# Splitting the first x chunk load into four row-tile DMAs, with per-tile squaring and tile-major first transposes

A Trainium2 kernel in raw Bass, reviewed for correctness before it was run.

## The reference

~~~python
import numpy as np
import jax
import jax.numpy as jnp
def _softmax(x, axis=-1):
    return jax.nn.softmax(x, axis=axis)
def _gelu(x):
    return jax.nn.gelu(x, approximate=True)
def _silu(x):
    return jax.nn.silu(x)
def _sigmoid(x):
    return jax.nn.sigmoid(x)
def _layernorm(x, axis=-1, eps=1e-05):
    m = jnp.mean(x, axis=axis, keepdims=True)
    v = jnp.var(x, axis=axis, keepdims=True)
    return (x - m) / jnp.sqrt(v + eps)
def _scatter_add(tgt, idx, src, axis=0):
    return tgt.at[idx].add(src)
def _segment_sum(src, seg, n):
    return jax.ops.segment_sum(src, seg, n)
kernel_name = 'mk_cond_seq_d2_seqx_r2_607cf9'
def setup_inputs(seed: int=0):
    np.random.seed(seed)
    _w = jnp.asarray
    def _rec_inputs():
        import jax
        import jax.numpy as jnp
        _rk = jax.random.key(seed)
        x = -0.0003929 + 0.9999 * jax.random.normal(jax.random.fold_in(_rk, 1), (4, 1024, 512), jnp.float32)
        _lenS = 1024 - jax.random.randint(jax.random.fold_in(_rk, 7), (4,), 0, max(1, 1024 // 4) + 1, jnp.int32)
        _lenS2 = 1024 - jax.random.randint(jax.random.fold_in(_rk, 8), (4,), 0, max(1, 1024 // 4) + 1, jnp.int32)
        cond_256 = -0.0209273 + 1.04763 * jax.random.normal(jax.random.fold_in(_rk, 11), (4, 128), jnp.float32)
        return (x, cond_256)
    x, cond_256 = _rec_inputs()
    def _L0_cond_setup():
        import jax, jax.numpy as jnp
        import numpy as np
        EPS = 1e-06
        def act_quant(x):
            scale = 127.0 / jnp.clip(jnp.max(jnp.abs(x), axis=-1, keepdims=True), 1e-05, None)
            return jnp.clip(jnp.round(x * scale), -128.0, 127.0) / scale
        def weight_quant(w):
            scale = 1.0 / jnp.clip(jnp.mean(jnp.abs(w)), 1e-05, None)
            return jnp.clip(jnp.round(w * scale), -1.0, 1.0) / scale
        key = jax.random.key(seed)
        k0, k1, k2, k3, k4 = jax.random.split(key, 5)
        B, S, D, FF, C = (4, 2048, 512, 2048, 128)
        return {'x': jax.random.normal(k0, (B, S, D), jnp.float32), 'cond': jax.random.normal(k1, (B, C), jnp.float32), 'norm_w': jax.random.normal(k2, (D, C), jnp.float32) * 0.02, 'up_w': jax.random.normal(k3, (2 * FF, D), jnp.float32) * 0.02, 'down_w': jax.random.normal(k4, (D, FF), jnp.float32) * 0.02}
    _L0_cond_all = _L0_cond_setup()
    _L0_cond_in = {k: v for k, v in _L0_cond_all.items() if k in ('norm_w', 'up_w', 'down_w')}
    del _L0_cond_all
    def _L1_cond_setup():
        import jax, jax.numpy as jnp
        import numpy as np
        DIM = 512
        BN = 128
        H = 128
        DELTA_SCALE = 0.1
        key = jax.random.key(seed)
        ks = jax.random.split(key, 10)
        B, L = (16, 1024)
        def init(k, shape, fan_in):
            bound = 1.0 / np.sqrt(fan_in)
            return jax.random.uniform(k, shape, jnp.float32, -bound, bound)
        return {'x': jax.random.normal(ks[0], (B, L, DIM), jnp.float32), 'h_lang': jax.random.normal(ks[1], (B, H), jnp.float32), 'Wd': init(ks[2], (BN, DIM), DIM), 'bd': init(ks[3], (BN,), DIM), 'Wu': init(ks[4], (DIM, BN), BN), 'bu': init(ks[5], (DIM,), BN), 'Wdd': init(ks[6], (BN * DIM, H), H), 'bdd': init(ks[7], (BN * DIM,), H), 'Wdu': init(ks[8], (DIM * BN, H), H), 'bdu': init(ks[9], (DIM * BN,), H)}
    _L1_cond_all = _L1_cond_setup()
    _L1_cond_in = {k: v for k, v in _L1_cond_all.items() if k in ('Wd', 'bd', 'Wu', 'bu', 'Wdd', 'bdd', 'Wdu', 'bdu')}
    del _L1_cond_all
    return {'x': x, 'cond_256': cond_256, 'L0_cond_norm_w': _L0_cond_in['norm_w'], 'L0_cond_up_w': _L0_cond_in['up_w'], 'L0_cond_down_w': _L0_cond_in['down_w'], 'L1_cond_Wd': _L1_cond_in['Wd'], 'L1_cond_bd': _L1_cond_in['bd'], 'L1_cond_Wu': _L1_cond_in['Wu'], 'L1_cond_bu': _L1_cond_in['bu'], 'L1_cond_Wdd': _L1_cond_in['Wdd'], 'L1_cond_bdd': _L1_cond_in['bdd'], 'L1_cond_Wdu': _L1_cond_in['Wdu'], 'L1_cond_bdu': _L1_cond_in['bdu']}
def reference(x, cond_256, L0_cond_norm_w, L0_cond_up_w, L0_cond_down_w, L1_cond_Wd, L1_cond_bd, L1_cond_Wu, L1_cond_bu, L1_cond_Wdd, L1_cond_bdd, L1_cond_Wdu, L1_cond_bdu):
    import jax
    import jax.numpy as jnp
    def _L0_cond_ref(x, cond, norm_w, up_w, down_w):
        import jax, jax.numpy as jnp
        import numpy as np
        EPS = 1e-06
        def act_quant(x):
            scale = 127.0 / jnp.clip(jnp.max(jnp.abs(x), axis=-1, keepdims=True), 1e-05, None)
            return jnp.clip(jnp.round(x * scale), -128.0, 127.0) / scale
        def weight_quant(w):
            scale = 1.0 / jnp.clip(jnp.mean(jnp.abs(w)), 1e-05, None)
            return jnp.clip(jnp.round(w * scale), -1.0, 1.0) / scale
        scale = cond @ norm_w.T + 1.0
        ms = jnp.mean(x * x, axis=-1, keepdims=True)
        h = x * (scale[:, None, :] * jax.lax.rsqrt(ms + EPS))
        u = h @ up_w.T
        val, gate = jnp.split(u, 2, axis=-1)
        h = val * jax.nn.gelu(gate, approximate=False)
        hq = h + jax.lax.stop_gradient(act_quant(h) - h)
        wq = down_w + jax.lax.stop_gradient(weight_quant(down_w) - down_w)
        y = hq @ wq.T
        return y + x
    def _L1_cond_ref(x, h_lang, Wd, bd, Wu, bu, Wdd, bdd, Wdu, bdu):
        import jax, jax.numpy as jnp
        import numpy as np
        DIM = 512
        BN = 128
        H = 128
        DELTA_SCALE = 0.1
        B, L, D = x.shape
        dWd = ((h_lang @ Wdd.T + bdd) * DELTA_SCALE).reshape(B, BN, D)
        dWu = ((h_lang @ Wdu.T + bdu) * DELTA_SCALE).reshape(B, D, BN)
        Wd_b = Wd + dWd
        Wu_b = Wu + dWu
        down = jax.nn.relu(jnp.einsum('bld,bnd->bln', x, Wd_b) + bd)
        up = jnp.einsum('bln,bdn->bld', down, Wu_b) + bu
        return x + up
    x = _L0_cond_ref(x, cond_256, L0_cond_norm_w, L0_cond_up_w, L0_cond_down_w)
    x = _L1_cond_ref(x, cond_256, L1_cond_Wd, L1_cond_bd, L1_cond_Wu, L1_cond_bu, L1_cond_Wdd, L1_cond_bdd, L1_cond_Wdu, L1_cond_bdu)
    return x
_drawn_inputs = setup_inputs
def setup_inputs(seed=0):
    import zlib
    import numpy as np
    out = dict(_drawn_inputs(seed))
    spreads = {}
    factors = {'L1_cond_bd': 5.009}
    for name, (base, spread) in spreads.items():
        noise = np.random.default_rng([zlib.crc32(name.encode()), seed]).standard_normal(out[name].shape)
        drawn = base * np.exp(spread * noise) if base else spread * noise
        out[name] = jnp.asarray(drawn.astype(out[name].dtype))
    for name, factor in factors.items():
        out[name] = (out[name] * factor).astype(out[name].dtype)
    return out
~~~

## The kernel before

This version passed the check below.

Parts that the change does not touch are left out, as marked.

~~~python
from contextlib import ExitStack
import concourse.bass as bass
from concourse import mybir
F32 = mybir.dt.float32
F16 = mybir.dt.float16
BF16 = mybir.dt.bfloat16
I32 = mybir.dt.int32
ALU = mybir.AluOpType
ACT = mybir.ActivationFunctionType
AX = mybir.AxisListType
RMAX = bass.bass_isa.ReduceOp.max
P = 128
ROUND = 1.5 * 2.0 ** 23
DELTA_SCALE = 0.1
EPS = 1e-6
COND_BITS = 14
X_BITS = 9
W_BITS = 14
def conditioned_block(nc, x, cond, norm_w, up_w, down_w, Wd, bd, Wu, bu, Wdd, bdd, Wdu, bdu, out):
    NB, L, D = x.shape
    C = cond.shape[1]
    FF = down_w.shape[1]
    BN = Wd.shape[0]
    N = NB * L
    CH = 512
    NCH = N // CH
    TT = CH // P
    KD = D // P
    FT = FF // P
    HB = C // 32
    HALF = CH // 2
    assert C == P and BN == P and D == CH and L == 2 * CH and NB == 4 and FT == 16 and TT == 4 and KD == 4
    xt = x.rearrange("b l d -> (b l) d")
    ot = out.rearrange("b l d -> (b l) d")
    x1_dram = nc.dram_tensor("x1_scratch", (N, D), F32, kind="Internal").ap()
    def rows(ap, c):
        return ap[bass.ds(c * CH, CH), :].rearrange("(t p) d -> p t d", p=P)
    with ExitStack() as ctx:
        def sb(name, shape, dt):
            return ctx.enter_context(nc.sbuf_tensor(name, shape, dt))
        def sem(name):
            return ctx.enter_context(nc.semaphore(name))
# ... lines 43 to 55 left out
        xl = x_halves[:, :, 1]
        xn = sb("xn", [P, TT, D], F32)
        xr = sb("xr", [P, 2, D], F32)
        g = sb("g", [P, 2, CH], F32)
# ... lines 60 to 65 left out
        dsum = sb("dsum", [P, 16, 16], F32)
        identf = sb("identf", [P, P], F32)
        identb = sb("identb", [P, P], BF16)
        ones = sb("ones", [P, P], F32)
# ... lines 70 to 99 left out
        bank = [ctx.enter_context(nc.psum_tensor(f"bank{i}", [P, 512], F32)) for i in range(8)]
        GATE, VAL = [bank[0], bank[1]], [bank[2], bank[3]]
        Y, HY, TA, TB = bank[4:8]
# ... lines 103 to 114 left out
        def w_bank(jj):
            return (GATE[1], VAL[1]) if jj == 1 else (Y, TB)
        def x_bank(c, k):
            return (TA, GATE[0], VAL[0], HY)[k] if isinstance(c, int) and c < 0 else TA
        x1_buf = [xn, x_split[:, 0, :].rearrange("p (t d) -> p t d", t=TT)]
        x1T = w_hi_reg[:, 0:2 * KD * CH].rearrange("p (a k t) -> p a k t", a=2, k=KD)
        out_buf = w_hi_reg[:, 2 * KD * CH:].rearrange("p (a t d) -> p a t d", a=2, t=TT)
# ... lines 122 to 140 left out
        piece_biased, piece_quant, mean_step, cond_abs_done, base_done, gelu_loaded = (sem(n) for n in (
            "piece_biased", "piece_quant", "mean_step", "cond_abs_done", "base_done", "gelu_loaded"))
        x_in, x_squared, ms_done, x_rstd, x_scaled = sem("x_in"), sem("x_squared"), sem("ms_done"), sem("x_rstd"), sem("x_scaled")
        ta_full, ta_freed, x_hi_done = sem("ta_full"), sem("ta_freed"), sem("x_hi_done")
        gate_full, val_full, gelu_done, h_done, abs_done, max_done = (sem(n) for n in (
            "gate_full", "val_full", "gelu_done", "h_done", "abs_done", "max_done"))
        absrun_turned, max_read, scale_step, s_turned, s_bc_done = (sem(n) for n in (
            "absrun_turned", "max_read", "scale_step", "s_turned", "s_bc_done"))
        h_scaled, q_done = sem("h_scaled"), sem("q_done")
        nat_in = [sem(f"nat_in{i}") for i in range(2)]
        nat_turned, nat_split, nat_split_rest, delta_mm, delta_sum, delta_read, delta_out = (sem(n) for n in (
            "nat_turned", "nat_split", "nat_split_rest", "delta_mm", "delta_sum", "delta_read", "delta_out"))
        xr_in = [sem(f"xr_in{i}") for i in range(2)]
        x1_out = [sem(f"x1_out{i}") for i in range(2)]
        y_full, y_done = sem("y_full"), sem("y_done")
        bu_in, bd_in = sem("bu_in"), sem("bd_in")
        x1_in = [sem(f"x1_in{i}") for i in range(2)]
        x1_turned, x1T_done = sem("x1_turned"), sem("x1T_done")
        round_added, q_done_act = sem("round_added"), sem("q_done_act")
        wd_copied, x1_biased, down_full, relu_done, up_full, up_done = (sem(n) for n in (
            "wd_copied", "x1_biased", "down_full", "relu_done", "up_full", "up_done"))
        out_done = [sem(f"out_done{i}") for i in range(2)]
        TA_BASE = KD
        TA_MEAN = TA_BASE + 2 + KD - 1
        TA_PIECE = TA_MEAN + 2
        TA0 = TA_PIECE + FT // 2
        def squares_in(c, j):
            return [t for t, a in enumerate((0, 0, 1, 1) if is_first(c) else (2, 3, 4, 5)) if a == j]
        def scalings_in(c, j):
            return [t for t, a in enumerate((2, 2, 3, 3) if is_first(c) else (7, 7, 8, 8)) if a == j]
        def turn_in(c, j):
            k = j - (4 if is_first(c) else 10)
            return [k] if 0 <= k < KD else []
        def mean_slot(c):
            return 1 if is_first(c) else 5
        def is_first(c):
            return isinstance(c, int) and c == 0
        def ta_x(c, k):
            if isinstance(c, int) and c < 0:
                return k
            if is_first(c):
                return TA_BASE + 2 + k + (k == KD - 1)
            return TA0 + KD * (c - 1) + k
        block = ctx.enter_context(nc.Block())
        def chunks(eng, run):
            run(0, 0, 0)
            with eng.Fori(0, NCH // 2 - 1) as i:
                run(2 * i + 1, 1, i + 1)
                run(2 * i + 2, 0, i + 1)
            run(NCH - 1, 1, None)
        @block.sync
        def _(sp):
            def load_x(c):
                if not is_first(c):
                    sp.wait_ge(ta_full, ta_x(c - 2, KD - 1) + 1)
                sp.dma_start(xn[:, :, :], rows(xt, c)).then_inc(x_in, 16)
            def load_up(jj):
                if jj >= 3:
                    sp.wait_ge(w_turned, 2 * (jj - 2))
                for i in range(2):
                    r = (jj + FT * i) * P
                    sp.dma_start(upn(jj, i), up_w[r:r + P, :]).then_inc(upn_in[jj % 3], 16)
            def load_rows(dt):
                if dt == 3:
                    sp.wait_ge(rows_summed, 4)
                sp.dma_start(down_rows(dt), down_w[dt * P:(dt + 1) * P, :]).then_inc(rows_in, 16)
            def load_pieces(i):
                for p in (2 * i, 2 * i + 1):
                    if i == 0 and p == 0:
                        sp.wait_ge(ta_full, TA_BASE + 2)
                    if i > 0:
                        sp.wait_ge(piece_quant, 4 * (i - 1) + 3 + p % 2)
                    dt, fb = p // 4, p % 4
                    sp.dma_start(piece(p), down_w[dt * P:(dt + 1) * P, fb * 512:(fb + 1) * 512]).then_inc(piece_in[p % 2], 16)
            def load_nat(c, j, stored=None):
                i = j // 2
                if j % 2 == 0:
                    src = Wdd[bass.ds((4 * c + i // 2) * 4 * D, 4 * D), :].rearrange(
                        "(q k r e) h -> k q r (e h)", q=4, k=KD, e=4)
                    for kk in range(2):
                        if kk == 1 and stored is not None:
                            sp.wait_ge(*stored)
                        sp.dma_start(nat[:, 0, kk, :], src[2 * (i % 2) + kk]).then_inc(nat_in[0], 16)
                else:
                    src = Wdu[bass.ds((FT * c + 2 * i) * 4 * BN, 2 * 4 * BN), :].rearrange(
                        "(a p e) h -> p a (e h)", a=2, e=4)
                    sp.dma_start(nat[:, 1, :, :], src).then_inc(nat_in[1], 16)
            def load_xr(c, t):
                if t >= 2:
                    sp.wait_ge(x1_out[t % 2], 16 * (2 * c + 1))
                sp.dma_start(xr[:, t % 2, :], xt[bass.ds(c * CH + t * P, P), :]).then_inc(xr_in[t % 2], 16)
            def store_x1(c, t):
                sp.wait_ge(y_done, TT * c + t + 1)
                sp.dma_start(x1_dram[bass.ds(c * CH + t * P, P), :], xr[:, t % 2, :]).then_inc(x1_out[t % 2], 16)
            def load_x1(c, par):
                sp.dma_start(x1_buf[par][:, :, :], rows(x1_dram, c)).then_inc(x1_in[par], 16)
            def load_next_x1(c, par):
                sp.wait_ge(x1_biased, TT * (c + 1))
                load_x1(c + 2, par)
            def store_out(c, par):
                sp.wait_ge(up_done, TT * (c + 1))
                sp.dma_start(rows(ot, c), out_buf[:, par, :, :]).then_inc(out_done[par], 16)
            def run(c, par, b):
                first, last = is_first(c), b is None
                for j in range(FT):
                    if first and j < FT - 4:
                        load_up(j + 4)
                    if not last and not first and j == 1:
                        load_x(c + 1)
                    if last and j == 4:
                        sp.wait_ge(ta_full, ta_x(c - 1, KD - 1) + 1)
                        load_x1(0, 0)
                        sp.wait_ge(val_full, FT * c)
                        load_x1(1, 1)
                    if not (last and j >= FT - 3):
                        sp.wait_ge(nat_turned, FT * c + j + 2)
                        if j < FT - 3:
                            load_nat(c, j + 3)
                        else:
                            stored = {FT - 3: (x1_out[0], 32 * c), FT - 1: (x1_out[1], 32 * c)}.get(j)
                            load_nat(c + 1, j + 3 - FT, None if first else stored)
                    if first and j == 4:
                        load_rows(3)
                        load_pieces(0)
                    if first and 7 <= j < 14:
                        load_pieces(j - 6)
                    if not first:
                        if j in (7, 8):
                            load_xr(c - 1, j - 7)
                        if 10 <= j < 10 + TT:
                            store_x1(c - 1, j - 10)
                        if j in (11, 12):
                            load_xr(c - 1, j - 9)
            sp.dma_start(cond_rows[:, :], cond).then_inc(cond_in, 16)
            sp.dma_start(g[:, 0, :].rearrange("p (k c) -> p k c", k=KD),
                         norm_w.rearrange("(k p) c -> p k c", p=P)).then_inc(small_in, 16)
            load_x(0)
            load_up(0)
            load_up(1)
            load_nat(0, 0)
            load_up(2)
            load_nat(0, 1)
            load_rows(0)
            sp.dma_start(base[0], Wd).then_inc(base_in, 16)
            sp.wait_ge(cond_turned, 1)
            sp.dma_start(base[1], bdd.rearrange("(n d) -> n d", d=D)).then_inc(base_in, 16)
            sp.dma_start(base[2].rearrange("p (k n) -> p k n", k=KD),
                         Wu.rearrange("(k p) n -> p k n", p=P)).then_inc(base_in, 16)
            sp.dma_start(base[3].rearrange("p (k n) -> p k n", k=KD),
                         bdu.rearrange("(k p n) -> p k n", p=P, n=BN)).then_inc(base_in, 16)
            with nc.allow_non_contiguous_dma(reason="128 words, once"):
                sp.dma_start(bdc[:, :], bd.rearrange("(n a) -> n a", a=1)).then_inc(bd_in, 16)
            load_rows(1)
            load_rows(2)
            load_up(3)
            sp.wait_ge(nat_turned, 1)
            load_nat(0, 2)
            load_x(1)
            chunks(sp, run)
            c = NCH - 1
            for t in range(2):
                sp.wait_ge(x1_out[t], 32 * c)
                load_xr(c, t)
            sp.wait_ge(nat_turned, FT * NCH - 1)
            sp.dma_start(bu_bc, bu.rearrange("(a d) -> a d", a=1).to_broadcast([P, D])).then_inc(bu_in, 16)
            for par in range(2):
                load_next_x1(par, par)
            for par in range(2):
                store_out(par, par)
            for t in range(TT):
                store_x1(c, t)
                if t < 2:
                    load_xr(c, t + 2)
            for i in range(2):
                sp.wait_ge(x1_out[i], 16 * 2 * NCH)
            with sp.Fori(1, NB - 1) as b:
                for par in range(2):
                    load_next_x1(2 * b + par, par)
                    store_out(2 * b + par, par)
            store_out(NCH - 2, 0)
            for t in range(TT):
                sp.wait_ge(up_done, TT * (NCH - 1) + t + 1)
                sp.dma_start(ot[(NCH - 1) * CH + t * P:(NCH - 1) * CH + (t + 1) * P, :], out_buf[:, 1, t, :]).then_inc(out_done[1], 16)
            for par in range(2):
                sp.wait_ge(out_done[par], 16 * (NCH // 2 + (TT - 1) * par))
        @block.gpsimd
        def _(pool):
            pool.memset(identf[:, :], 0.0).then_inc(ident_ready, 1)
            pool.memset(identb[:, :], 0.0).then_inc(ident_ready, 1)
            pool.wait_ge(ident_ready, 2)
            for m in (identf, identb):
                pool.affine_select(out=m[:, :], in_=m[:, :], compare_op=ALU.not_equal, fill=1.0, base=0,
                                   pattern=[[-1, P]], channel_multiplier=1).then_inc(ident_ready, 1)
# ... lines 334 to 337 left out
            def norm_x(n):
                pool.wait_ge(ms_done, n + 1)
                pool.tensor_tensor(rstd[:, :], ss[:, :], mhalf[:, :], ALU.pow).then_inc(x_rstd, 1)
            def split_nat(c, j):
                ty, n = j % 2, FT * c + j
                pool.wait_ge(nat_turned, n + 1)
                if not (is_first(c) and j == 0):
                    pool.wait_ge(delta_mm, n)
                t, r = (x.rearrange("p k a m -> p (k a m)") for x in (natT[:, ty, :, :, :], nat_r))
                pool.tensor_tensor(r, t, leading(t), ALU.subtract).then_inc(nat_split, 1)
                pool.wait_ge(nat_split, 2 * n + 1)
                r, b3 = (x[:, 0, :, :].rearrange("p a m -> p (a m)") for x in (nat_r, nat_b3))
                pool.tensor_tensor(b3, r, leading(r), ALU.subtract).then_inc(nat_split, 1)
                if is_first(c):
                    r, b3 = (x[:, 1, :, :].rearrange("p a m -> p (a m)") for x in (nat_r, nat_b3))
                    pool.tensor_tensor(b3, r, leading(r), ALU.subtract).then_inc(nat_split_rest, 1)
            def run(c, par, b):
                first, last = is_first(c), b is None
                for j in range(FT):
                    if j == mean_slot(c) + 1 and not last:
                        norm_x(c + 1)
                    if j < FT - 1:
                        split_nat(c, j + 1)
                    elif not last:
                        split_nat(c + 1, 0)
            pool.wait_ge(setup_dve, 3)
            pool.wait_ge(cond_abs_done, 2)
            pool.partition_all_reduce(allmax[:, :], absmax[:, :], P, RMAX).then_inc(setup_pool, 1)
            norm_x(0)
            split_nat(0, 0)
            chunks(pool, run)
            pool.wait_ge(delta_out, 4 * NCH)
            pool.wait_ge(bu_in, 16)
            def batch(b):
                if not is_first(b):
                    pool.wait_ge(down_full, 2 * b)
                pool.tensor_copy(wd_now,
                                 wd_all[:, :, bass.ds(b, 1), :].rearrange("p k b n -> p k (b n)")).then_inc(wd_copied, 1)
                for par in range(2):
                    c = 2 * b + par
                    pool.wait_ge(x1_turned, KD * (c + 1))
                    if not is_first(b):
                        pool.wait_ge(out_done[par], 16 * b)
                    for t in range(TT):
                        pool.tensor_tensor(out_buf[:, par, t, :], x1_buf[par][:, t, :], bu_bc,
                                           ALU.add).then_inc(x1_biased, 1)
            batch(0)
            with pool.Fori(1, NB) as b:
                batch(b)
        @block.scalar
        def _(act):
            def square_x(n, par, t):
                if t == 0:
                    act.wait_ge(x_in, 16 * (n + 1))
                    if not is_first(n):
                        act.wait_ge(x_rstd, n)
                act.activation(xl[:, par, t, :].bitcast(BF16), xn[:, t, :], ACT.Square, accum_out=ss[:, t:t + 1]).then_inc(x_squared, 1)
            def scale_x(n, t):
                if t == 0:
                    act.wait_ge(x_rstd, n + 1)
                act.activation(xn[:, t, :], xn[:, t, :], ACT.Copy, scale=rstd[:, t:t + 1]).then_inc(x_scaled, 1)
            def x_hi(c, par, k):
                if k == 0:
                    act.wait_ge(sc_copied, c + 2)
                act.wait_ge(ta_full, ta_x(c, k) + 1)
                act.activation(xh[:, par, k, :], x_bank(c, k)[:, :], ACT.Copy, scale=sc_now[:, k:k + 1]).then_inc(x_hi_done, 1)
            def w_square(jj):
                act.wait_ge(upn_in[jj % 3], 32 * (jj // 3 + 1))
                for i in range(2):
                    m = 2 * jj + i
                    if m > 0:
                        act.wait_ge(w_squared, m)
                    act.activation(xr[:, 1, :], upn(jj, i), ACT.Square, accum_out=wss[:, m:m + 1]).then_inc(w_squared, 1)
            def w_hi_half(jj):
                for i in range(2):
                    m, ft = 2 * jj + i, jj + FT * i
                    act.wait_ge(w_turned, m + 1)
                    act.activation(w_hi[:, :, ft * P:(ft + 1) * P],
                                   w_bank(jj)[i][:, :].rearrange("p (k f) -> p k f", k=KD), ACT.Copy).then_inc(w_hi_done, 1)
            def copy_pieces(i):
                dt, f0 = i // 2, 8 * (i % 2)
                act.wait_ge(ta_full, TA_PIECE + i + 1)
                act.activation(wqT[:, f0:f0 + 8, dt * P:(dt + 1) * P],
                               TA[:, :].bitcast(BF16).rearrange("p (f d) -> p f d", f=8), ACT.Copy).then_inc(ta_freed, 1)
            def copy_scales(c):
                act.wait_ge(s_turned, c + 1)
                act.activation(s_bc[:, :], TB[:, :], ACT.Copy).then_inc(s_bc_done, 1)
            def run(c, par, b):
                first, last = is_first(c), b is None
                for j in range(FT):
                    n = FT * c + j
                    act.wait_ge(gate_full, n + 1)
                    if first:
                        act.wait_ge(desc_done, max(1, j - 1))
                    if not (first and j < 2):
                        act.wait_ge(max_done, n - 1)
                    act.activation(g[:, j % 2, :], GATE[j % 2][:, :], ACT.Gelu,
                                   scale=desc[:, 2 * j + 1:2 * j + 2]).then_inc(gelu_done, 1)
                    if first and j + 2 < FT:
                        w_hi_half(j + 2)
                    if first and j + 3 < FT:
                        w_square(j + 3)
                    if not first and j == 0:
                        copy_scales(c - 1)
                    act.wait_ge(h_done, n + 1)
                    act.activation(g[:, j % 2, :], h[:, j, :], ACT.Abs).then_inc(abs_done, 1)
                    if not last:
# ... lines 445 to 463 left out
            act.wait_ge(ident_ready, 3)
            act.activation(dummy[:, :], identf[:, 0:1], ACT.Gelu).then_inc(gelu_loaded, 1)
            act.wait_ge(setup_pe, 1)
            act.activation(g[:, 1, :], GATE[0][:, :], ACT.Copy).then_inc(setup_act, 1)
# ... lines 468 to 517 left out
        def _(dve):
# ... lines 519 to 550 left out
            def x_lo(c, par, k):
# ... lines 552 to 554 left out
                dve.wait_ge(x_hi_done, KD * n + k + 1)
                dve.scalar_tensor_tensor(xl[:, par, k, :], x_bank(c, k)[:, :], sc_now[:, k:k + 1], xh[:, par, k, :],
                                         ALU.mult, ALU.subtract).then_inc(ta_freed, 1)
            def finish_max(c):
# ... lines 559 to 575 left out
            def quant_pieces(i):
# ... lines 577 to 579 left out
                if i > 0:
                    dve.wait_ge(ta_full, TA_PIECE + i)
                for p in (2 * i, 2 * i + 1):
                    dve.wait_ge(piece_quant, 4 * i + 1 + p % 2)
                    dve.tensor_scalar(piece_q(p), piece(p), ROUND, None, ALU.subtract).then_inc(piece_quant, 1)
            def turn_nat(c, j):
                ty, n = j % 2, FT * c + j
                dve.wait_ge(nat_in[ty], (16, 32)[1 - ty] * (FT // 2 * c + j // 2 + 1))
                if not (is_first(c) and j < 2):
                    dve.wait_ge(delta_mm, n - 1)
                for kk in range(2):
# ... lines 591 to 597 left out
            def add_deltas(c, half):
                e = 2 * c + half
                sums = HY[:, :].rearrange("p (g v w) -> p g v w", v=2, w=16)
                dve.wait_ge(delta_mm, FT // 2 * (e + 1))
                if not (is_first(c) and half == 0):
                    dve.wait_ge(delta_out, 2 * e)
                dve.tensor_scalar(dsum[:, :, :], sums[:, :, 0, :], delta_unit[:, 0:1], None, ALU.mult).then_inc(delta_sum, 1)
# ... lines 605 to 620 left out
            def turn_next_nat(c, j, last):
                if j < FT - 1:
                    turn_nat(c, j + 1)
                elif not last:
                    turn_nat(c + 1, 0)
            def run(c, par, b):
                first, last = is_first(c), b is None
                for j in range(FT):
                    n = FT * c + j
# ... lines 630 to 640 left out
                    if first and j == 2:
                        dve.wait_ge(ta_full, TA_BASE + 1)
                        dve.tensor_copy(wd_all[:, :, 0, :], TA[:, :].rearrange("p (k n) -> p k n", k=KD)).then_inc(ta_freed, 1)
                    if first and j == 3:
                        dve.wait_ge(ta_full, TA_BASE + 2)
                        dve.tensor_copy(wu_all[:, 0, :], TA[:, :]).then_inc(ta_freed, 1)
                    if first and j == 7:
                        dve.wait_ge(ta_full, TA_MEAN + 1)
                        dve.tensor_scalar(wtot[:, 1:2], TA[:, 0:1], 1.0 / (D * FF), 1e-5, ALU.mult,
                                          ALU.max).then_inc(ta_freed, 1)
# ... lines 651 to 732 left out
            dve.tensor_scalar(sc[:, :, :], sc[:, :, :], inv2[:, 0:1], 2.0 ** X_BITS, ALU.mult, ALU.mult).then_inc(setup_dve, 1)
            dve.wait_ge(x_rstd, 1)
            for t in range(TT):
                dve.tensor_scalar(xn[:, t, :], xn[:, t, :], rstd[:, t:t + 1], None, ALU.mult).then_inc(x_scaled, 1)
            w_exponents(0)
            w_scale(0)
# ... lines 739 to 794 left out
        def _(pe):
            def turn_w(jj):
                for i in range(2):
# ... lines 798 to 805 left out
                    for k in range(KD):
                        mm = pe.transpose(w_bank(jj)[i][:, k * P:(k + 1) * P], upn(jj, i)[:, k * P:(k + 1) * P], identf[:, :])
                    mm.then_inc(w_turned, 1)
            def turn_x(c, k):
                n, u = c + 1, ta_x(c, k)
                if k == 0:
                    pe.wait_ge(x_scaled, TT * (n + 1))
                if not (isinstance(u, int) and u < KD):
                    pe.wait_ge(ta_freed, u)
                for t in range(TT):
                    mm = pe.transpose(x_bank(c, k)[:, t * P:(t + 1) * P], xn[:, t, k * P:(k + 1) * P], identf[:, :])
                mm.then_inc(ta_full, 1)
            def turn_pieces(i):
                pe.wait_ge(piece_quant, 4 * i + 4)
                pe.wait_ge(ta_freed, TA_PIECE + i)
                for p in (2 * i, 2 * i + 1):
                    for a in range(4):
                        o = (4 * (p % 2) + a) * P
                        mm = pe.transpose(TA[:, :].bitcast(BF16)[:, o:o + P], piece_q(p)[:, a * P:(a + 1) * P], identb[:, :])
                mm.then_inc(ta_full, 1)
            def up_products(par, ft, bank, done):
                cols = slice(ft * P, (ft + 1) * P)
                for k in range(KD):
                    pe.matmul(bank[:, :], w_hi[:, k, cols], xh[:, par, k, :], start=(k == 0), stop=False)
                    pe.matmul(bank[:, :], w_hi[:, k, cols], xl[:, par, k, :], start=False, stop=False)
                    mm = pe.matmul(bank[:, :], w_lo[:, k, cols], xh[:, par, k, :], start=False, stop=(k == KD - 1))
                mm.then_inc(done, 1)
            def delta_products(c, j):
                ty, i = j % 2, j // 2
                pe.wait_ge(nat_split, 2 * (FT * c + j) + 2)
                pe.wait_ge(nat_split_rest, FT * c + j + 1)
                if j == 8:
                    pe.wait_ge(delta_read, 2 * c + 1)
                if j == 0 and not is_first(c):
                    pe.wait_ge(delta_read, 2 * c)
                i %= FT // 4
                for kk in range(2):
# ... lines 843 to 846 left out
                    for a in range(HB):
                        for v, w in enumerate(parts):
                            mm = pe.matmul(HY[:, o:o + 32], w[:, a * P:(a + 1) * P],
                                           cond_diag[:, a, :, :, :].rearrange("p v q b -> p (v q b)"),
                                           start=(a == 0 and v == 0), stop=(a == HB - 1 and v == 2))
                mm.then_inc(delta_mm, 1)
            def turn_absrun(c):
                pe.wait_ge(max_done, FT * (c + 1))
                for t in range(TT):
                    mm = pe.transpose(TB[:, t * P:(t + 1) * P], absrun[:, t * P:(t + 1) * P], identf[:, :])
                mm.then_inc(absrun_turned, 1)
            def spread_scales(c):
                pe.wait_ge(scale_step, 4 * c + 3)
                for t in range(TT):
                    mm = pe.transpose(TB[:, t * P:(t + 1) * P], s4[:, t:t + 1].to_broadcast([P, P]), identf[:, :])
                mm.then_inc(s_turned, 1)
            def down_products(c, t, banks=(Y,)):
                if t == 0:
                    pe.wait_ge(ta_freed, TA0)
                if len(banks) == 1:
                    pe.wait_ge(q_done, FT * (c + 1))
                elif t == 0:
                    pe.wait_ge(q_done, FT * c + FT // 2)
                if t >= len(banks):
                    pe.wait_ge(y_done, TT * c + t + 1 - len(banks))
                bank = banks[t % len(banks)]
                for f in range(FT):
                    mm = pe.matmul(bank[:, :], q[:, f, t * P:(t + 1) * P], wqT[:, f, :], start=(f == 0), stop=(f == FT - 1))
                mm.then_inc(y_full, 1)
            def run(c, par, b):
                first, last = is_first(c), b is None
                if first:
                    pe.wait_ge(ta_freed, KD)
                else:
                    pe.wait_ge(h_done, FT * c - 1)
                for j in range(FT):
# ... lines 883 to 889 left out
                        delta_products(c - 1, FT - 1)
                    if first and j == 1:
                        pe.wait_ge(cond_ready, 10)
                        pe.wait_ge(consts_ready, 3)
                    if j > 0:
                        delta_products(c, j - 1)
                    if first and j in (2, 3):
                        if j == 2:
                            pe.wait_ge(base_done, 2)
                        pe.wait_ge(ta_freed, TA_BASE + j - 2)
                        for k in range(KD):
                            mm = pe.transpose(TA[:, k * P:(k + 1) * P], base[2 * (j - 2)][:, k * P:(k + 1) * P], identf[:, :])
                        mm.then_inc(ta_full, 1)
                    if not first and j == 0:
                        turn_absrun(c - 1)
                    if first and j == 0:
                        turn_w(1)
                    if first and j + 2 < FT:
                        turn_w(j + 2)
                    if first and j == 7:
                        pe.wait_ge(mean_step, 1)
                        pe.wait_ge(ta_freed, TA_MEAN)
                        pe.matmul(TA[:, 0:1], ones[:, :], wtot[:, 0:1], start=True, stop=True).then_inc(ta_full, 1)
                    if not (first and j < 2):
                        pe.wait_ge(h_done, n - 1)
                    up_products(par, j, VAL[j % 2], val_full)
                    if not first and j == 0:
                        spread_scales(c - 1)
                    if not last:
                        for k in turn_in(c, j):
                            turn_x(c, k)
                    if first and j >= 8:
                        turn_pieces(j - 8)
                    if not first and 9 <= j < 9 + TT:
                        down_products(c - 1, j - 9)
            pe.wait_ge(ident_ready, 4)
            pe.wait_ge(cond_in, 16)
            pe.wait_ge(cond_spread, 1)
            pe.transpose(VAL[0][:, 0:NB], cond_rows[:, :], identf[0:NB, 0:NB])
            for a in range(HB):
                mm = pe.transpose(VAL[0][:, NB * (a + 1):NB * (a + 2)], cond_rep[:, a * P:(a + 1) * P], identf[0:NB, 0:NB])
            mm.then_inc(cond_turned, 1)
            pe.wait_ge(small_in, 16)
            for k in range(KD):
                mm = pe.transpose(GATE[0][:, k * P:(k + 1) * P], g[:, 0, k * P:(k + 1) * P], identf[:, :])
            mm.then_inc(setup_pe, 1)
            pe.wait_ge(setup_act, 1)
            pe.wait_ge(cond_copied, 2)
            for k in range(KD):
                mm = pe.matmul(GATE[1][:, k * NB:(k + 1) * NB], g[:, 1, k * P:(k + 1) * P], condT[:, :], start=True, stop=True)
            mm.then_inc(setup_pe, 1)
            for k in range(KD):
                turn_x(-1, k)
            turn_w(0)
            chunks(pe, run)
            def turn_x1(c, b, par, slices=range(KD)):
                if 0 in slices:
                    pe.wait_ge(x1_in[par], 16 * (b + 1))
                for k in slices:
                    if not is_first(c):
                        pe.wait_ge(x1T_done, KD * (c - 1) + k + 1)
                    else:
                        pe.wait_ge((gelu_done, h_done)[k % 2], FT * NCH - 1 + k // 2)
                    for t in range(TT):
                        mm = pe.transpose(x1_bank[k][:, t * P:(t + 1) * P], x1_buf[par][:, t, k * P:(k + 1) * P], identf[:, :])
                    mm.then_inc(x1_turned, 1)
            def down_layer(c, b, par):
                pe.wait_ge(wd_copied, b + 1)
                pe.wait_ge(x1T_done, KD * (c + 1))
                if not is_first(c):
                    pe.wait_ge(relu_done, c)
                for k in range(KD):
                    mm = pe.matmul(TA[:, :], wd_now[:, k, :], x1T[:, par, k, :], start=(k == 0), stop=(k == KD - 1))
                mm.then_inc(down_full, 1)
            def up_layer(c, b, par):
                pe.wait_ge(relu_done, c + 1)
                for t in range(TT):
                    if t == 0 and not is_first(c):
                        pe.wait_ge(up_done, TT * (c - 1) + 1)
                    if t == 1 and not is_first(c):
                        pe.wait_ge(up_done, TT * c)
                    if t == 2 and not (isinstance(c, int) and c < 2):
                        pe.wait_ge(y_done, TT * NCH)
                    if t == 3:
                        pe.wait_ge(up_done, TT * c + 2)
                    pe.matmul(up_bank[t][:, :], down_T[:, par, t * P:(t + 1) * P],
                              wu_all[:, bass.ds(b, 1), :].rearrange("p b d -> p (b d)"),
                              start=True, stop=True).then_inc(up_full, 1)
            turn_x1(0, 0, 0)
            delta_products(NCH - 1, FT - 1)
            turn_absrun(NCH - 1)
            turn_x1(1, 0, 1, (0, 1))
            spread_scales(NCH - 1)
            turn_x1(1, 0, 1, (2, 3))
            down_layer(0, 0, 0)
            down_layer(1, 0, 1)
            pe.wait_ge(delta_out, 4 * NCH)
            pe.wait_ge(s_bc_done, NCH)
            pe.wait_ge(y_done, TT * (NCH - 1))
            up_layer(0, 0, 0)
            up_layer(1, 0, 1)
            turn_x1(2, 1, 0)
            pe.wait_ge(relu_done, 2)
            pe.wait_ge(up_done, 2 * TT - 1)
# ... lines 994 to 1013 left out
INPUTS = ["x", "cond_256", "L0_cond_norm_w", "L0_cond_up_w", "L0_cond_down_w", "L1_cond_Wd", "L1_cond_bd", "L1_cond_Wu",
          "L1_cond_bu", "L1_cond_Wdd", "L1_cond_bdd", "L1_cond_Wdu", "L1_cond_bdu"]
def kernel(**inputs):
# ... lines 1017 to 1021 left out
    for name in INPUTS:
        a = np.ascontiguousarray(inputs[name])
        arrays[f"in_{name}"] = a
        args.append(nc.dram_tensor(f"in_{name}", a.shape, mybir.dt.from_np(a.dtype), kind="ExternalInput").ap())
    out = nc.dram_tensor("out_y", arrays["in_x"].shape, F32, kind="ExternalOutput").ap()
# ... lines 1027 to 1030 left out
~~~

## The change

The change shortens the prologue of the conditioned block. Instead of one 512-row DMA for chunk 0, SP issues four 128-row DMAs, so ScalarE can square tile t once `x_in` reaches `16 * (t + 1)`. TensorE then turns chunk 0 tile by tile, waiting on `x_scaled` for each tile, so its transposes overlap VectorE's scaling of the later tiles. Later chunks still load with one DMA, and their wait moves to `16 * (n + TT)`.

~~~diff
--- before.py
+++ after.py
@@ -190,10 +190,9 @@
             run(NCH - 1, 1, None)
         @block.sync
         def _(sp):
             def load_x(c):
-                if not is_first(c):
-                    sp.wait_ge(ta_full, ta_x(c - 2, KD - 1) + 1)
+                sp.wait_ge(ta_full, ta_x(c - 2, KD - 1) + 1)
                 sp.dma_start(xn[:, :, :], rows(xt, c)).then_inc(x_in, 16)
             def load_up(jj):
                 if jj >= 3:
                     sp.wait_ge(w_turned, 2 * (jj - 2))
@@ -273,9 +272,10 @@
                             load_xr(c - 1, j - 9)
             sp.dma_start(cond_rows[:, :], cond).then_inc(cond_in, 16)
             sp.dma_start(g[:, 0, :].rearrange("p (k c) -> p k c", k=KD),
                          norm_w.rearrange("(k p) c -> p k c", p=P)).then_inc(small_in, 16)
-            load_x(0)
+            for t in range(TT):
+                sp.dma_start(xn[:, t, :], xt[t * P:(t + 1) * P, :]).then_inc(x_in, 16)
             load_up(0)
             load_up(1)
             load_nat(0, 0)
             load_up(2)
@@ -386,12 +386,13 @@
                 batch(b)
         @block.scalar
         def _(act):
             def square_x(n, par, t):
-                if t == 0:
-                    act.wait_ge(x_in, 16 * (n + 1))
-                    if not is_first(n):
-                        act.wait_ge(x_rstd, n)
+                if is_first(n):
+                    act.wait_ge(x_in, 16 * (t + 1))
+                elif t == 0:
+                    act.wait_ge(x_in, 16 * (n + TT))
+                    act.wait_ge(x_rstd, n)
                 act.activation(xl[:, par, t, :].bitcast(BF16), xn[:, t, :], ACT.Square, accum_out=ss[:, t:t + 1]).then_inc(x_squared, 1)
             def scale_x(n, t):
                 if t == 0:
                     act.wait_ge(x_rstd, n + 1)
@@ -937,10 +938,14 @@
             pe.wait_ge(cond_copied, 2)
             for k in range(KD):
                 mm = pe.matmul(GATE[1][:, k * NB:(k + 1) * NB], g[:, 1, k * P:(k + 1) * P], condT[:, :], start=True, stop=True)
             mm.then_inc(setup_pe, 1)
-            for k in range(KD):
-                turn_x(-1, k)
+            for t in range(TT):
+                pe.wait_ge(x_scaled, t + 1)
+                for k in range(KD):
+                    mm = pe.transpose(x_bank(-1, k)[:, t * P:(t + 1) * P], xn[:, t, k * P:(k + 1) * P], identf[:, :])
+                    if t == TT - 1:
+                        mm.then_inc(ta_full, 1)
             turn_w(0)
             chunks(pe, run)
             def turn_x1(c, b, par, slices=range(KD)):
                 if 0 in slices:
~~~

## The check

The check is the build for the chip, then a run in the instruction-level simulator with its race detector on. The run must end, and the outputs must be finite and agree with the reference within bounds. The ways it can end:

A. it passes
B. a data race: two accesses to the same memory (SBUF, PSUM or DRAM) that nothing orders, a PSUM bank conflict among them
C. a semaphore race: a wait that different increments can meet, or an increment or clear that is not ordered with a wait and can change what the wait sees
D. deadlock or hang: instructions wait on each other for ever, whether the build finds the cycle, the simulator stops, or the run times out
E. NaN or inf turns up in an output or on the way
F. wrong values: finite, but they differ from the reference by more than the check allows
G. a read of memory that was never written or still holds another tile's data, or an access out of bounds
H. the build refuses the kernel: no space, an operand or instruction that the hardware rules do not allow, or a check of the builder such as low-precision accumulation
I. the chip stops the program with an error

## The review, before the run

**`x_in`, chunk 0 (highest risk).** SP issues four DMAs back to back, with no wait between them: `sp.dma_start(xn[:, t, :], xt[t * P:(t + 1) * P, :]).then_inc(x_in, 16)`. All four are in flight together on one semaphore. ScalarE waits at intermediate values, `act.wait_ge(x_in, 16 * (t + 1))`, that is 16, 32, 48 and 64. Only 64 is unambiguous.

The value 16 can be reached by tile 0's full increment, by tile 1's, or by a mix of partial increments. The page "DMA: Bandwidth & Descriptors" of the Trainium skill says a DMA's 16 is made of increments from engines that finish independently. It adds that completion is not FIFO per issuing engine, and it asks for one semaphore per in-flight slot. Issue order on SP's queue therefore does not tie 16 to tile 0. The activation reading `xn[:, 0, :]` is not ordered after the DMA that writes it. The same holds for tiles 1 and 2.

The surrounding kernel avoids this everywhere it can be seen:
- `upn_in[jj % 3]`, `piece_in[p % 2]`, `xr_in[t % 2]`, `x1_in[par]` and `nat_in[0]`/`nat_in[1]` each give a slot its own semaphore.
- Where several DMAs share one, the visible waits take the whole sum: `32 * (jj // 3 + 1)` for the two `upn` loads, 32 per even `nat` load, and `16 * (NCH // 2 + (TT - 1) * par)` for the final stores.
- The old `x_in` had one DMA in flight.

`rows_in` and `base_in` also carry several loads, but their waits are in lines not shown. If one of them waits at partial sums while several of its loads can be in flight together, and passed, that would be a counterexample.

**`x_in`, later chunks.** After chunk 0 the count is 64, and `load_x(n)` brings it to 64 + 16n = `16 * (n + TT)`. The `load_x(1)` DMA waits for `ta_full` ≥ `ta_x(-1, 3) + 1` = 4, which follows all uses of chunk 0. Each later load is alone in flight. Safe.

**Removed guard in `load_x`.** The remaining callers pass 1 or `c + 1` with c ≥ 1, so `c - 2` is never below -1. Safe.

**`xn` reuse.** `load_x(1)` overwrites `xn` only after `ta_full` = 4. The fourth increment is on the transpose t = 3, k = 3, the last of an in-order engine. Safe.

**`x_scaled`.** VectorE increments once per tile in order, after `x_rstd` ≥ 1. PE waits for 1, 2, 3 and 4. ScalarE's increments for chunk 1 need `x_rstd` ≥ 2, which depends on a load behind `ta_full` = 4, so they cannot meet these waits early. Safe.

**`ta_full`.** The `t == TT - 1` branch gives one increment for each k in order, four in all. Later values such as `TA_BASE` are unchanged. Bank k is complete when the count reaches k + 1, as `x_hi` expects. Safe.

**PSUM banks.** The loop alternates over `TA`, `GATE[0]`, `VAL[0]` and `HY`. Earlier readers of `GATE[0]` and `VAL[0]` are covered by `setup_act` and `cond_copied`. ScalarE reads `TA` only after its last transpose. Each transpose overwrites its own 128 columns, so interleaving banks changes no data. Safe.

**Layout and numerics.** `xn[:, t, :]` from rows t*128 to t*128+127 equals the old `(t p) d -> p t d`. Shapes, dtypes and arithmetic are unchanged. No new wait closes a cycle.

**Statistics.** Nothing visible in the change reorders `ss`, `ms_done` or `x_rstd`. If a tile were squared before landing, `ss[:, t:t + 1]` would be wrong or NaN. The race detector should object to the wait before any value check does.

**Least trust:** `act.wait_ge(x_in, 16 * (t + 1))` for t = 0, 1, 2 against four concurrent DMAs on `x_in`.

A 15%, B 9%, C 71%, D 1%, E 1%, F 1%, G 1%, H 1%, I 0%.

Forecast: C.

## The result

The version failed with a semaphore race.

~~~text
SemaphoreRace: Activation (I-1574) waits for semaphore $134 x_in >= 16, which can be met by SP (I-54) (incremented it to 16) and also by SP (I-57) (incremented it to 64): on hardware the wait may pass after either.
~~~

## The repair

A later version passed the same check. Against the failing version:

~~~diff
--- before.py
+++ after.py
@@ -134,18 +134,19 @@
         setup_pe, setup_act, setup_dve, setup_pool = (sem(n) for n in ("setup_pe", "setup_act", "setup_dve", "setup_pool"))
         desc_done, cond_spread, cond_turned, cond_copied, cond_ready, sc_copied = (sem(n) for n in ("desc_done", "cond_spread", "cond_turned", "cond_copied", "cond_ready", "sc_copied"))
         upn_in = [sem(f"upn_in{i}") for i in range(3)]
         w_squared, w_expd, w_scaled, w_turned = sem("w_squared"), sem("w_expd"), sem("w_scaled"), sem("w_turned")
         w_hi_done, w_lo_done = sem("w_hi_done"), sem("w_lo_done")
         rows_in, rows_summed = sem("rows_in"), sem("rows_summed")
         piece_in = [sem(f"piece_in{i}") for i in range(2)]
         piece_biased, piece_quant, mean_step, cond_abs_done, base_done, gelu_loaded = (sem(n) for n in (
             "piece_biased", "piece_quant", "mean_step", "cond_abs_done", "base_done", "gelu_loaded"))
+        x0_in = [sem(f"x0_in{t}") for t in range(TT)]
         x_in, x_squared, ms_done, x_rstd, x_scaled = sem("x_in"), sem("x_squared"), sem("ms_done"), sem("x_rstd"), sem("x_scaled")
         ta_full, ta_freed, x_hi_done = sem("ta_full"), sem("ta_freed"), sem("x_hi_done")
         gate_full, val_full, gelu_done, h_done, abs_done, max_done = (sem(n) for n in (
             "gate_full", "val_full", "gelu_done", "h_done", "abs_done", "max_done"))
         absrun_turned, max_read, scale_step, s_turned, s_bc_done = (sem(n) for n in (
             "absrun_turned", "max_read", "scale_step", "s_turned", "s_bc_done"))
         h_scaled, q_done = sem("h_scaled"), sem("q_done")
         nat_in = [sem(f"nat_in{i}") for i in range(2)]
         nat_turned, nat_split, nat_split_rest, delta_mm, delta_sum, delta_read, delta_out = (sem(n) for n in (
@@ -268,19 +269,19 @@
                             load_xr(c - 1, j - 7)
                         if 10 <= j < 10 + TT:
                             store_x1(c - 1, j - 10)
                         if j in (11, 12):
                             load_xr(c - 1, j - 9)
             sp.dma_start(cond_rows[:, :], cond).then_inc(cond_in, 16)
             sp.dma_start(g[:, 0, :].rearrange("p (k c) -> p k c", k=KD),
                          norm_w.rearrange("(k p) c -> p k c", p=P)).then_inc(small_in, 16)
             for t in range(TT):
-                sp.dma_start(xn[:, t, :], xt[t * P:(t + 1) * P, :]).then_inc(x_in, 16)
+                sp.dma_start(xn[:, t, :], xt[t * P:(t + 1) * P, :]).then_inc(x0_in[t], 16)
             load_up(0)
             load_up(1)
             load_nat(0, 0)
             load_up(2)
             load_nat(0, 1)
             load_rows(0)
             sp.dma_start(base[0], Wd).then_inc(base_in, 16)
             sp.wait_ge(cond_turned, 1)
             sp.dma_start(base[1], bdd.rearrange("(n d) -> n d", d=D)).then_inc(base_in, 16)
@@ -382,21 +383,21 @@
                         pool.tensor_tensor(out_buf[:, par, t, :], x1_buf[par][:, t, :], bu_bc,
                                            ALU.add).then_inc(x1_biased, 1)
             batch(0)
             with pool.Fori(1, NB) as b:
                 batch(b)
         @block.scalar
         def _(act):
             def square_x(n, par, t):
                 if is_first(n):
-                    act.wait_ge(x_in, 16 * (t + 1))
+                    act.wait_ge(x0_in[t], 16)
                 elif t == 0:
-                    act.wait_ge(x_in, 16 * (n + TT))
+                    act.wait_ge(x_in, 16 * n)
                     act.wait_ge(x_rstd, n)
                 act.activation(xl[:, par, t, :].bitcast(BF16), xn[:, t, :], ACT.Square, accum_out=ss[:, t:t + 1]).then_inc(x_squared, 1)
             def scale_x(n, t):
                 if t == 0:
                     act.wait_ge(x_rstd, n + 1)
                 act.activation(xn[:, t, :], xn[:, t, :], ACT.Copy, scale=rstd[:, t:t + 1]).then_inc(x_scaled, 1)
             def x_hi(c, par, k):
                 if k == 0:
                     act.wait_ge(sc_copied, c + 2)
~~~

## Which parts matter

Each of these was run through the same check:

- only the part of the repair at lines 143 to 143 (from `x_in, x_squared, ms_done, x_rstd, x_scaled = sem("x_in"), sem("x_squar`) of the failing version: failed with a semaphore race, as before
- the repair without its part at lines 277 to 277 (from `sp.dma_start(xn[:, t, :], xt[t * P:(t + 1) * P, :]).then_inc(x_in, 16)`) of the failing version: deadlocked ("DeadlockException: Deadlock detected! / simulate(): machine quiescent with 68 timeline(s) still parked — deadlock: /   core 0 I-1574: parked on DeviceAcquire { device: Engine { engine: Activation, component: WAIT_STAGE }, role: OTHER, parts: DeviceParts { mask: 65535, mode: 0 } }")
- the repair without its part at lines 391 to 393 (from `act.wait_ge(x_in, 16 * (t + 1))`) of the failing version: deadlocked ("DeadlockException: Deadlock detected! / simulate(): machine quiescent with 68 timeline(s) still parked — deadlock: /   core 0 I-1574: parked on DeviceAcquire { device: Engine { engine: Activation, component: WAIT_STAGE }, role: OTHER, parts: DeviceParts { mask: 65535, mode: 0 } }")

## Why

**The fault.** The prologue issues four DMAs in a row on SP, each ending in `.then_inc(x_in, 16)`, with no wait between them. All four can be in flight at once and all raise one semaphore.

ScalarE then reads that semaphore at values meant to name single tiles: `act.wait_ge(x_in, 16 * (t + 1))`, so 16, 32, 48 and 64. The total after four loads is 4 × 16 = 64, so only the last value needs every increment. The value 16 says that sixteen increments arrived, not that they came from tile 0.

**The message.** It names a wait for `x_in >= 16`. In `square_x` only the first chunk with t = 0 gives 16, because the other branch starts at 16 × (1 + 4) = 80. So I-1574 waits on behalf of the square of row tile 0.

The message offers I-54 (to 16) and I-57 (to 64) as increments that can meet the wait. The span I-54 to I-57 fits the four loads of the loop. The waits for 32 and 48 have the same weakness, but the check stopped at the first, so no run shows them reported.

**The repair.** It has three parts:
- `x0_in = [sem(f"x0_in{t}") for t in range(TT)]` gives one semaphore per row tile.
- The loads change to `.then_inc(x0_in[t], 16)`.
- The wait becomes `act.wait_ge(x0_in[t], 16)`, and the later wait becomes `16 * n`.

Each `x0_in[t]` is raised by one DMA only, so 16 can mean nothing but that DMA's completion. This is a cure: the missing order between each load and its reader now exists.

The change to `16 * n` is bookkeeping. `x_in` now counts only `load_x(1)` onwards, one load at a time, so it stands at 16n after load n. Keeping `16 * (n + TT)` would ask for 80 at n = 1, when only 16 has been counted. That variant was not run alone.

**What the part runs decide.** The declaration alone failed with the same race. Neither the increment change nor the wait change can be left out:
- Without the part at line 277, no instruction raises `x0_in`. The first square waits for `x0_in[0]` for ever, and the run deadlocked.
- Without the part at lines 391 to 393, the first square waits for `x_in >= 16` while the four loads raise `x0_in`. The first increment of `x_in` left is SP's `load_x(1)`. Ahead of it in SP's order stands `load_up(3)`, which waits for `w_turned` ≥ 2 from `turn_w(0)`. On PE that follows the transposes behind `pe.wait_ge(x_scaled, t + 1)`, and VectorE raises `x_scaled` only after `x_rstd` ≥ 1. GpSimd raises that after `ms_done`, whose producer is left out but must consume the squares. So ScalarE waits for SP, and SP for ScalarE.

**Not involved.** The guard removed from `load_x` and the tile-major transposes with their `x_scaled` waits stay unchanged in the version that passed.

**Not settled.** The evidence does not say why the message picks I-54 and I-57 rather than the loads between. No value error from the early wait was seen.

## On a chip

It could also do harm on a chip: the square of tile 0, 1 or 2 could read rows that have not landed and put a wrong sum of squares into `ss`. The Trainium skill's page "DMA: Bandwidth & Descriptors" supports this, since it reports stale partitions, seen in one test program on trn2, when two DMAs in flight share a semaphore. For this kernel itself no hardware run is shown.

## The review in hindsight

The review was right, in letter and in cause. The deciding step was "All four are in flight together on one semaphore", followed by the count that of 16, 32, 48 and 64 "Only 64 is unambiguous". It looked for a wait between the loads, found none, and did not accept SP's issue order as a substitute.

It strengthened this by comparing with `upn_in`, `xr_in` and the other per-slot semaphores, and with waits that ask for the whole sum, while noting that the waits on `rows_in` and `base_in` could not be seen. It also predicted that the race detector would object to the wait before any value check. It cleared the `load_x` guard, the later `x_in` counts and the new transposes; the version that passed keeps the guard removal and the transposes unchanged.

## What to carry to other kernels

When one DMA is split into several so that a consumer can start early, check every wait below the full sum. If two of the pieces can be in flight together on one semaphore, an intermediate value does not name a piece. Give each piece its own semaphore, or wait for the total and check that no further DMA can raise that semaphore before the wait is met. When increments move to another semaphore, move the waits and recount every later threshold in the same change, since moving only one side deadlocked here.
